# A change to a kernel

A Trainium2 kernel in raw Bass. Each change is traced through the code before it is run; then its result is given, and at the end why.

## The kernel

This version passes the check below. Parts that the changes do not touch are left out, as marked.

~~~python
from contextlib import ExitStack
import concourse.bass as bass
from concourse import mybir
F32 = mybir.dt.float32
# ... lines 5 to 10 stand in the diff
P = 128
EPS = 1e-5
WEIGHT_SCALE = 256.0
UNSCALE = 1.0 / WEIGHT_SCALE
MASKED = -1e30
LOWEST = -3.0e38
def perceiver_kernel(nc, x, ctx_in, mask, kv_gate, gamma_media, beta_media, gamma_media_cols, gamma_lat, beta_lat,
                     wq, wk_t, wv, wout, w1, w2, gate_w_t, kv_latents, out):
    B, NQ, D = x.shape
    F = ctx_in.shape[1]
    HEADS = 8
    DH = D // HEADS
    DT = D // P
    TOK = B * NQ
    TT = TOK // P
    HQ_TILES = HEADS * NQ // P
# ... lines 27 to 34 left out
    CH = 416
    LAST = KEYS - (CHUNKS - 1) * CH
    LAST_MEDIA = LAST - NQ
    assert LAST <= 512 and FULL == 12 and DT == 4 and HQ_TILES == 4 and TT == 4
    es = ExitStack()
    first_half = ExitStack()
    with es:
        def keep(name, shape, dt):
            return es.enter_context(nc.sbuf_tensor(name, shape, dt))
        def sb(name, shape, dt):
            return first_half.enter_context(nc.sbuf_tensor(name, shape, dt))
        def sem(name):
            return es.enter_context(nc.semaphore(name))
        xres = keep("residual", [P, TT, D], F32)
        oT = [keep("heads_t_hi", [P, HQ_TILES, TOK], F16), keep("heads_t_lo", [P, HQ_TILES, TOK], F16)]
        ident = keep("ident", [P, P], F32)
# ... lines 51 to 54 left out
        pT = [[sb(f"probs_t{i}_{h}", [P, KT, P], F16) for h in ("hi", "lo")] for i in range(2)]
# ... lines 56 to 94 left out
        s_id, s_half, s_zero = sem("ident_ready"), sem("minus_half_ready"), sem("q_blockdiag_zeroed")
# ... lines 96 to 99 left out
        s_whi, s_wlo = sem("weights_hi"), sem("weights_lo")
# ... lines 101 to 127 left out
        def cells(t, last, tiles=range(KT)):
# ... lines 129 to 131 left out
        block = first_half.enter_context(nc.Block())
        @block.sync
        def _(sp):
            sp.dma_start(xres[:], x.rearrange("b n d -> (b n) d").rearrange("(t p) d -> p t d", p=P)).then_inc(s_xin, 16)
            sp.dma_start(wq_f, wq.rearrange("(t p) n -> p t n", p=P)).then_inc(s_wq, 16)
            sp.dma_start(wk_f, wk_t.rearrange("(t p) n -> p t n", p=P)).then_inc(s_wk, 16)
            sp.dma_start(wv_f, wv.rearrange("(t p) n -> p t n", p=P)).then_inc(s_wv, 16)
            sp.wait_ge(s_lat, 2 * TT)
            sp.dma_start(kv_latents.rearrange("(t p) d -> p t d", p=P), kvl).then_inc(s_kvst, 16)
            sp.wait_ge(s_kvst, 16)
            def load_batch(b, first):
                if first:
                    sp.wait_ge(s_whi, 3)
                    sp.wait_ge(s_wlo, 3)
                    sp.wait_ge(s_bk, 1)
                else:
                    sp.wait_ge(s_nh, KT * b)
                    sp.wait_ge(s_nl, KT * b)
                    sp.wait_ge(s_mf, b)
                bs = bass.ds(b, 1) if not isinstance(b, int) else slice(b, b + 1)
                sp.dma_start(xs[:, 0:FULL, :], ctx_in[bs, 0:FULL * P, :].rearrange("o (t p) d -> p (o t) d", p=P)).then_inc(s_ctx, 16)
                sp.dma_start(xs[0:REM, FULL, :], ctx_in[bs, FULL * P:F, :].rearrange("o p d -> (o p) d")).then_inc(s_ctx, 16)
                sp.dma_start(xs[0:NQ, LAT, :], kv_latents.rearrange("(b n) d -> b n d", n=NQ)[bs, :, :].rearrange("o p d -> (o p) d")).then_inc(s_ctx, 16)
                sp.dma_start(mask_u8[:, :], mask[bs, :].broadcast_to((P, F))).then_inc(s_mk, 16)
            load_batch(0, True)
            with sp.Fori(1, B) as b:
                load_batch(b, False)
        @block.gpsimd
        def _(pool):
            pool.dma_start(gl_bc, gamma_lat.broadcast_to((P, D))).then_inc(s_aff, 16)
            pool.dma_start(bl_bc, beta_lat.broadcast_to((P, D))).then_inc(s_aff, 16)
            pool.dma_start(gm_bc[:], gamma_media.broadcast_to((P, D))).then_inc(s_aff, 16)
            pool.dma_start(bm_bc[:], beta_media.broadcast_to((P, D))).then_inc(s_aff, 16)
            pool.dma_start(gm_col[:], gamma_media_cols).then_inc(s_aff, 16)
            pool.dma_start(gate_c[:], kv_gate.broadcast_to((P, 1))).then_inc(s_aff, 16)
            pool.memset(ident[:], 0.0).then_inc(s_id, 1)
            pool.memset(masked[:], MASKED).then_inc(s_half, 1)
            pool.memset(half[:], -0.5).then_inc(s_half, 1)
            pool.wait_ge(s_id, 1)
            pool.affine_select(out=ident[:], in_=ident[:], compare_op=ALU.not_equal, fill=1.0, base=0,
                               pattern=[[-1, P]], channel_multiplier=1).then_inc(s_id, 1)
            pool.wait_ge(s_half, 2)
            for n in range(2):
                pool.wait_ge(s_st, 3 * (n + 1))
                pool.tensor_tensor(rstd[:, 0:TT], mv[:, 0:TT, 1], half[:, 0:TT], ALU.pow).then_inc(s_rs, 1)
            def media_rstd(n):
                pool.wait_ge(s_ve, n)
                pool.tensor_tensor(rstd[:], mv[:, :, 1], half[:], ALU.pow).then_inc(s_rd, 1)
            def mask_bias(b1):
                pool.wait_ge(s_mk, b1 * 16)
                pool.tensor_tensor(pool_spare[:], masked[:], masked[:], ALU.add)
                pool.tensor_copy(mask_f[:], mask_u8[:]).then_inc(s_mc, 1)
                pool.wait_ge(s_mc, b1)
                pool.tensor_tensor(mask_f[:], mask_f[:], masked[:, 0:1].broadcast_to((P, F)), ALU.mult).then_inc(s_mf, 1)
            media_rstd(1)
            mask_bias(1)
            with pool.Fori(1, B) as b:
                media_rstd(b + 1)
                pool.wait_ge(s_sfree, CHUNKS * HQ_TILES * b)
                mask_bias(b + 1)
        @block.scalar
        def _(act):
# ... lines 194 to 196 left out
            split_hi(wqs[0], wq_f, WEIGHT_SCALE).then_inc(s_whi, 1)
            act.wait_ge(s_wk, 16)
            split_hi(wk[0][:], wk_f, WEIGHT_SCALE).then_inc(s_whi, 1)
            act.wait_ge(s_wv, 16)
            split_hi(wvs[0][:], wv_f, WEIGHT_SCALE).then_inc(s_whi, 1)
# ... lines 202 to 204 left out
            act.wait_ge(s_zero, 1)
# ... lines 206 to 212 left out
            def take(kind, b):
# ... lines 214 to 222 left out
                if kind[0] == "P":
                    dst = pT[kind[1] % 2][0]
                    if kind[2] < 3:
                        split_hi(dst[:, 4 * kind[2]:4 * kind[2] + 4, :], p[:].rearrange("p (k q) -> p k q", q=P)).then_inc(done, 1)
                    else:
                        split_hi(dst[0:REM, FULL, :], p[0:REM, 0:P])
                        split_hi(dst[0:NQ, LAT, :], p[0:NQ, P:2 * P]).then_inc(done, 1)
                elif kind[0] == "x":
                    i = kind[1]
                    if i < 12:
                        act.activation(xT[0][:, i % 4, (i // 4) * 512:(i // 4) * 512 + 512], p[:], ACT.Copy,
                                       scale=gm_col[:, i % 4:i % 4 + 1]).then_inc(done, 1)
                    elif i == 12:
                        for dt in range(DT):
                            last = act.activation(xT[0][:, dt, FULL * P:F], p[:, dt * REM:(dt + 1) * REM], ACT.Copy,
                                                  scale=gm_col[:, dt:dt + 1])
# ... lines 239 to 296 left out
        def _(dve):
# ... lines 298 to 377 left out
            def take(kind, b):
# ... lines 379 to 387 left out
                if kind[0] == "P":
                    hi, lo = pT[kind[1] % 2]
# ... lines 390 to 418 left out
            def chunk_max(t, c, b):
# ... lines 420 to 422 left out
                lo = c * CH
# ... lines 424 to 453 left out
            def row_low(tiles, b):
                for k in tiles:
                    n = NQ if k == LAT else P
                    dve.wait_ge(s_nh, KT * b + k + 1)
                    dve.tensor_tensor(xn[1][0:n, k, :], xs[0:n, k, :], xn[0][0:n, k, :], ALU.subtract).then_inc(s_nl, 1)
            def normalise(tiles, n):
                dve.wait_ge(s_rd, n)
                for k in tiles:
                    dve.tensor_scalar(xs[:, k, :], xs[:, k, :], mv[:, k, 0:1], rstd[:, k:k + 1],
                                      ALU.subtract, ALU.mult).then_inc(s_norm, 1)
# ... lines 464 to 468 left out
            def batch(b, first, last):
                if not first:
                    attended(3, b - 1)
                dve.tensor_copy(qb_now[:], qb_all[:, bass.ds(b * HQ_TILES, HQ_TILES)]).then_inc(s_qbn, 1)
# ... lines 473 to 528 left out
        def _(pe):
            def product(out_, lhs, rhs, first, last):
                pe.matmul(out_, lhs[0], rhs[0], start=first, stop=False)
                pe.matmul(out_, lhs[0], rhs[1], start=False, stop=False)
                return pe.matmul(out_, lhs[1], rhs[0], start=False, stop=last)
# ... lines 534 to 539 left out
            pe.wait_ge(s_wlo, 1)
# ... lines 541 to 631 left out
            pe.wait_ge(s_wlo, 3)
# ... lines 633 to 667 left out
            p_rounds = [[], [], [], []]
            batch(0, True, False)
            with pe.Fori(1, B - 1) as b:
                batch(b, False, False)
            batch(B - 1, False, True)
# ... lines 673 to 687 stand in the diff
    DT = D // P
    TOK = TT * P
    NQ = P // 2
# ... lines 691 to 754 stand in the diff
            for k, w in enumerate((w1, w2)):
                if not first:
                    sp.wait_ge(s_wh[k], NJ * s + j - 1)
                    sp.wait_ge(s_wlo[k], NJ * s + j - 1)
                sp.dma_start(wst[k][j % 2][:], w[sets, j].rearrange("o p t h -> p (o t) h")).then_inc(s_wl[k][j % 2], 16)
        for j in range(NJ):
            load(0, j, j < 2)
        with sp.Fori(1, NSETS) as s:
# ... lines 763 to 788 stand in the diff
            for b in range(2):
# ... lines 790 to 830 stand in the diff
        def layernorm(src, dst, ready, n, done):
            for i in range(TT):
                dve.wait_ge(ready, i + 1)
                last = dve.bn_stats(stats[:, i, :], src[:, i, :])
            last.then_inc(s_st, 1)
            dve.wait_ge(s_st, 3 * n + 1)
            for i in range(TT):
                last = dve.bn_aggr(mv[:, i, :], stats[:, i, :])
# ... lines 839 to 849 stand in the diff
                r = slice(NQ * b, NQ * b + NQ)
                last = dve.tensor_reduce(smax[r, i:i + 1], pb[i][r, r], AX.X, ALU.max, negate=True)
            last.then_inc(s_mx, 1)
        for i in range(TT):
            dve.wait_ge(s_ex, i + 1)
            dve.reciprocal(srec[:, i:i + 1], ssum[:, i:i + 1]).then_inc(s_rc, 1)
        for i in range(TT):
            dve.wait_ge(s_rc, i + 1)
# ... lines 858 to 872 stand in the diff
        for i in range(TT):
            dve.wait_ge(s_g2, i + 1)
            dve.max_index(topi[:, i, :], top[:, i, :], logits[:, i, :]).then_inc(s_g3, 1)
# ... lines 876 to 926 stand in the diff
            pe.matmul(out_, lhs[0], rhs[0], start=first, stop=False)
            pe.matmul(out_, lhs[0], rhs[1], start=False, stop=False)
            return pe.matmul(out_, lhs[1], rhs[0], start=False, stop=last)
        pe.wait_ge(s_wol, 1)
        for i in range(TT):
            for t in range(DT):
                last = product(pb[i][:], [o[:, t, i * P:(i + 1) * P] for o in oT], [w[:, t, :] for w in wo], t == 0, t == DT - 1)
            last.then_inc(s_y, 1)
        for i in range(TT):
            pe.wait_ge(s_n2, i + 1)
            for dt in range(DT):
                last = pe.transpose(pb[4 + i][:, dt * P:(dt + 1) * P], x2n[:, i, dt * P:(dt + 1) * P], ident[:])
            last.then_inc(s_t2, 1)
        for i in range(TT):
            pe.wait_ge(s_c2, i + 1)
            pe.wait_ge(s_x1, i + 1)
            for dt in range(DT):
                last = pe.matmul(pb[i][:, 0:P], x2T[:, i, dt, :], x2T[:, i, dt, :], start=dt == 0, stop=dt == DT - 1)
            last.then_inc(s_ss, 1)
        for i in range(TT):
            pe.wait_ge(s_pn, i + 1)
            pe.matmul(pb[4 + i][:], pbd[:, i, :], x2n[:, i, :], start=True, stop=True).then_inc(s_so, 1)
        for i in range(TT):
            pe.wait_ge(s_n3, i + 1)
            for dt in range(DT):
                last = pe.transpose(pb[i][:, dt * P:(dt + 1) * P], x3n[:, i, dt * P:(dt + 1) * P], ident[:])
            last.then_inc(s_t3, 1)
        pe.wait_ge(s_wol, 2)
# ... lines 955 to 990 stand in the diff
    import numpy as np
    import concourse.bacc as bacc
    from concourse.bass_utils import run_bass_kernel_spmd
    nc = bacc.Bacc("TRN2", target_bir_lowering=False, num_devices=1)
# ... lines 995 to 998 left out
    D = x.shape[2]
    DT = D // P
    HC = 512
    w1 = np.concatenate([np.asarray(L0_ffn_shared_w1)[None], np.asarray(L0_ffn_experts_w1)])
    w2 = np.concatenate([np.asarray(L0_ffn_shared_w2)[None], np.asarray(L0_ffn_experts_w2)])
    sets, hidden, _ = w1.shape
    w1 = w1.reshape(sets, hidden // HC, HC, DT, P).transpose(0, 1, 4, 3, 2)
    w2 = w2.reshape(sets, D, hidden // HC, HC // P, P).transpose(0, 2, 4, 3, 1)
# ... lines 1007 to 1009 left out
    perceiver_kernel(
# ... lines 1011 to 1015 left out
        gamma_media=given("gamma_media", gamma_media.reshape(1, D)),
        beta_media=given("beta_media", np.asarray(L0_xattn_beta_media).reshape(1, D)),
        gamma_media_cols=given("gamma_media_cols", gamma_media.reshape(DT, P).T),
        gamma_lat=given("gamma_lat", np.asarray(L0_xattn_gamma_lat).reshape(1, D)),
        beta_lat=given("beta_lat", np.asarray(L0_xattn_beta_lat).reshape(1, D)),
# ... lines 1021 to 1023 left out
        wout=given("wout", np.asarray(L0_xattn_Wout)),
        w1=given("w1", w1),
        w2=given("w2", w2),
        gate_w_t=given("gate_w_t", gate_w.reshape(gate_w.shape[0], DT, P).transpose(2, 1, 0)),
        kv_latents=nc.dram_tensor("kv_latents", (x.shape[0] * x.shape[1], D), F32, kind="Internal").ap(),
# ... lines 1029 to 1032 left out
~~~

## The check

Each version is built for the chip and then run in the instruction-level simulator with its race detector on. The run must end, and the outputs must be finite and agree with the reference within bounds. A version can fail by a data race, a semaphore race, a deadlock, NaN or inf, wrong values, a read of memory that it has not written, or a refusal by the build. The simulator fills memory that was never written with NaN and refuses most reads of bytes that still belong to an earlier tile.

## Change 1, to the kernel above

~~~diff
--- before.py
+++ after.py
@@ -5,6 +5,7 @@
 F16 = mybir.dt.float16
 U8 = mybir.dt.uint8
 U32 = mybir.dt.uint32
+I32 = mybir.dt.int32
 ALU = mybir.AluOpType
 ACT = mybir.ActivationFunctionType
 AX = mybir.AxisListType
@@ -673,15 +674,6 @@
             give(("U", 3), B - 1)
             give(("V", 3), B - 1)
         first_half.close()
-        if w1 is None:
-            blk2 = es.enter_context(nc.Block())
-            s_dump = sem("dump")
-            @blk2.sync
-            def _(sp):
-                for h in range(2):
-                    sp.dma_start(out[h], oT[h][:]).then_inc(s_dump, 16)
-                sp.wait_ge(s_dump, 32)
-            return
         second_half(nc, es, xres, oT, ident, wout, w1, w2, gate_w_t, out)
 def second_half(nc, es, xres, oT, ident, wout, w1, w2, gate_w_t, out):
     TT, D = xres.shape[1], xres.shape[2]
@@ -691,64 +683,130 @@
     NSETS, NJ, _, _, HC = w1.shape
     HT = HC // P
     E = gate_w_t.shape[2]
+    assert NSETS == E + 1 and E % 2 == 0 and TOK % P == 0
     def sb(name, shape, dt):
         return es.enter_context(nc.sbuf_tensor(name, shape, dt))
     def sem(name):
         return es.enter_context(nc.semaphore(name))
-    wo_f = sb("wout_f32", [P, DT, D], F32)
-    wo = [sb("wout_hi", [P, DT, D], F16), sb("wout_lo", [P, DT, D], F16)]
+    CHUNK = 4 * HC
+    PARITY = NJ * 2 * 2 * CHUNK
+    wbuf = sb("weights_split", [P, 2 * PARITY], F16)
+    def split_weights(parity, j, k):
+        at = [(((parity * NJ + j) * 2 + k) * 2 + h) * CHUNK for h in range(2)]
+        return [wbuf[:, a:a + CHUNK].rearrange("p (t c) -> p t c", t=4) for a in at]
+    place = [PARITY]
+    def early(words, dt, parts):
+        n = words * (2 if dt == F32 else 1)
+        a = wbuf[:, place[0]:place[0] + n]
+        place[0] += n
+        return (a.bitcast(F32) if dt == F32 else a).rearrange("p (t c) -> p t c", t=parts)
+    wo_f = early(DT * D, F32, DT)
+    wo = [early(DT * D, F16, DT) for _ in range(2)]
+    x1 = early(TT * D, F32, TT)
+    x2n = early(TT * D, F32, TT)
+    x2T = early(TT * D, F32, TT).rearrange("p t (d q) -> p t d q", d=DT)
+    x3n = early(TT * D, F32, TT)
+    pbd = early(TT * P, F32, TT)
+    assert place[0] <= 2 * PARITY
+    place[0] = PARITY // 2
+    x3T = [early(DT * TOK, F16, DT) for _ in range(2)]
+    hT = [[early(HT * TOK, F16, HT) for _ in range(2)] for _ in range(2)]
+    hf = early(2 * TOK, F32, 2)
+    assert place[0] <= PARITY
+    x2 = xres
+    x3r = oT
     gw_f = sb("gate_w_f32", [P, DT, E], F32)
     gw = [sb("gate_w_hi", [P, DT, E], F16), sb("gate_w_lo", [P, DT, E], F16)]
-    x1 = sb("x_after_media", [P, TT, D], F32)
-    x2n = sb("x_self_norm", [P, TT, D], F32)
-    x2T = sb("x_self_norm_t", [P, TT, DT, P], F32)
-    acc = sb("x_after_self", [P, TT, D], F32)
-    x3n = sb("x_ffn_norm", [P, TT, D], F32)
-    x3T = [sb("x_ffn_t_hi", [P, DT, TOK], F16), sb("x_ffn_t_lo", [P, DT, TOK], F16)]
     stats = sb("stats2", [P, TT, 6], F32)
     mv = sb("mean_var2", [P, TT, 2], F32)
     rstd = sb("rstd2", [P, TT], F32)
     half = sb("minus_half2", [P, TT], F32)
-    pbd = sb("self_probs", [P, TT, P], F32)
     smax = sb("self_max", [P, TT], F32)
     ssum = sb("self_sum", [P, TT], F32)
     srec = sb("self_rec", [P, TT], F32)
-    iota8 = sb("iota8", [P, E], F32)
+    iota = sb("iota", [P, TOK], F32)
+    ident16 = sb("ident_f16", [P, P], F16)
+    before_f = sb("before_f32", [P, P], F32)
+    before = sb("before", [P, P], F16)
+    ones = sb("ones", [P, P], F16)
     logits = sb("gate_logits", [P, TT, E], F32)
     top = sb("top_values", [P, TT, 8], F32)
     topi = sb("top_index", [P, TT, 8], U32)
     topf = sb("top_index_f", [P, TT, 2], F32)
     gate = sb("gate_step", [P, TT, 4], F32)
-    gates = sb("gates", [P, TT, NSETS], F32)
-    g1hot = sb("gate_second", [P, TT, E], F32)
+    hot = [sb("first_choice", [P, TT, E], F32), sb("second_choice", [P, TT, E], F32)]
+    chosen = sb("chosen", [P, TT, E], F32)
+    chosen16 = sb("chosen_f16", [P, TT, E], F16)
+    gates = sb("gates", [P, TT, E], F32)
+    first_gate = sb("first_gate", [P, TT, E], F32)
+    gsplit = sb("gates_split", [P, TT, E, 2], F16)
+    slot = sb("slot", [P, TT, E], F32)
+    rank1 = sb("rank_step", [P, TT, E], F32)
+    PAD = 4
+    run = sb("block_sums", [1, 4, PAD + E], F32)
+    table = sb("counts", [1, E + E + 1], I32)
     wst = [[sb(f"w{k + 1}_f32_{i}", [P, 4, HC], F32) for i in range(2)] for k in range(2)]
-    wsp = [[[sb(f"w{k + 1}_{h}_{i}", [P, 4, HC], F16) for h in ("hi", "lo")] for i in range(2)] for k in range(2)]
-    hf = sb("hidden_f32", [P, 2, TOK], F32)
-    hT = [[sb(f"hidden_{h}_{i}", [P, HT, TOK], F16) for h in ("hi", "lo")] for i in range(2)]
+    sel = sb("selection", [P, TT, P], F16)
+    selT = sb("selection_t", [P, TOK], F16)
+    gnow = sb("gates_now", [P, TT, 2], F16)
+    gslot = sb("slot_gate", [P, 1], F32)
+    xb = [sb("block_x_hi", [P, DT, P], F16), sb("block_x_lo", [P, DT, P], F16)]
+    bf = sb("block_hidden_f32", [P, 2, HC], F32)
+    bT = [sb("block_hidden_hi", [P, NJ, HC], F16), sb("block_hidden_lo", [P, NJ, HC], F16)]
+    yb = [sb("block_y_hi", [P, D], F16), sb("block_y_lo", [P, D], F16)]
     pb = [es.enter_context(nc.psum_tensor(f"p_bank{i}", [P, 512], F32)) for i in range(8)]
+    p_y, p_t = pb[6], pb[7]
+    p_selT = p_t[:, 0:256].bitcast(F16)
+    p_gate = p_t[:, 256:257]
     s_wo, s_gw = sem("wout_loaded"), sem("gate_w_loaded")
     s_woh, s_wol = sem("wout_hi_ready"), sem("wout_lo_ready")
     s_y, s_x1 = sem("out_projected"), sem("x1_ready")
     s_half, s_zero, s_iota = sem("minus_half2_ready"), sem("self_probs_zeroed"), sem("iota_ready")
+    s_before, s_const = sem("before_ready"), sem("constants_f16")
     s_st, s_rs, s_n2 = sem("norm_stats"), sem("norm_rstd"), sem("self_norm_ready")
     s_t2, s_c2 = sem("self_transposed"), sem("self_t_ready")
     s_ss, s_mx, s_ex, s_pn = sem("self_scores"), sem("self_max_ready"), sem("self_exp"), sem("self_probs_ready")
-    s_so, s_acc, s_n3 = sem("self_out"), sem("x_after_self_ready"), sem("ffn_norm_ready")
+    s_so, s_x2, s_n3 = sem("self_out"), sem("x_after_self_ready"), sem("ffn_norm_ready")
     s_t3, s_h3, s_l3 = sem("ffn_transposed"), sem("ffn_t_hi"), sem("ffn_t_lo")
+    s_r3h, s_r3l = sem("ffn_rows_hi"), sem("ffn_rows_lo")
     s_lg, s_gt, s_ge = sem("gate_logits_product"), sem("gate_step_done"), sem("gate_exp")
-    s_gates = sem("gates_ready")
+    s_rk, s_rt = sem("ranks_product"), sem("routing_step")
+    s_cnt = sem("counts_ready")
     s_wl = [[sem(f"w{k + 1}_loaded{i}") for i in range(2)] for k in range(2)]
     s_wh = [sem(f"w{k + 1}_hi_ready") for k in range(2)]
     s_wlo = [sem(f"w{k + 1}_lo_ready") for k in range(2)]
     s_h, s_hf, s_hh, s_hl = sem("hidden_product"), sem("hidden_ready"), sem("hidden_hi"), sem("hidden_lo")
-    s_ye, s_yp = sem("ffn_added"), sem("ffn_product")
+    s_yp = sem("shared_product")
     s_out = sem("stored")
     s_rc = sem("self_reciprocal")
     s_g1, s_g2, s_g3, s_g4, s_g5 = (sem(f"gate_{n}") for n in ("logits", "top", "index", "weights", "onehot"))
+    s_sel, s_gp, s_tr, s_sc = sem("selection_ready"), sem("block_gathered"), sem("selection_transposed"), sem("block_scattered")
+    s_xh, s_xl = sem("block_x_hi_ready"), sem("block_x_lo_ready")
+    s_stc, s_gs = sem("selection_t_ready"), sem("slot_gate_ready")
+    s_bh, s_bf, s_bhh, s_bl = sem("block_hidden_product"), sem("block_hidden_ready"), sem("block_hidden_hi_ready"), sem("block_hidden_lo_ready")
+    s_by, s_yh, s_yl = sem("block_product"), sem("block_y_hi_ready"), sem("block_y_lo_ready")
+    s_ye = sem("ffn_added")
+    def all_blocks(eng, block):
+        eng.wait_ge(s_cnt, 1)
+        def expert(e, parity, last):
+            es_ = slice(e, e + 1) if isinstance(e, int) else bass.ds(e, 1)
+            eo_ = slice(E + e, E + e + 1) if isinstance(e, int) else bass.ds(E + e, 1)
+            count = eng.value_load(table[0:1, es_], min_val=0, max_val=TOK)
+            n0 = eng.value_load(table[0:1, eo_], min_val=0, max_val=2 * TOK // P + E)
+            block(e, 0, n0, parity, not last)
+            with eng.Fori(1, TOK // P) as k:
+                with eng.If(count > k * P):
+                    block(e, k, n0 + k, parity, False)
+        with eng.Fori(0, E // 2 - 1) as pair:
+            expert(pair * 2, 1, False)
+            expert(pair * 2 + 1, 0, False)
+        expert(E - 2, 1, False)
+        expert(E - 1, 0, True)
+        return eng.value_load(table[0:1, 2 * E:2 * E + 1], min_val=E, max_val=2 * TOK // P + E)
     block = es.enter_context(nc.Block())
     @block.sync
     def _(sp):
-        sp.dma_start(wo_f[:], wout.rearrange("(t p) n -> p t n", p=P)).then_inc(s_wo, 16)
+        sp.dma_start(wo_f, wout.rearrange("(t p) n -> p t n", p=P)).then_inc(s_wo, 16)
         sp.dma_start(gw_f[:], gate_w_t).then_inc(s_gw, 16)
         def load(s, j, first):
             sets = slice(s, s + 1) if isinstance(s, int) else bass.ds(s, 1)
@@ -763,26 +821,38 @@
             for j in range(NJ):
                 load(s, j, False)
         for i in range(TT):
-            sp.wait_ge(s_ye, TT * (NSETS - 1) + i + 1)
-            sp.dma_start(out.rearrange("b n d -> (b n) d")[i * P:(i + 1) * P, :], acc[:, i, :]).then_inc(s_out, 16)
+            sp.wait_ge(s_ye, i + 1)
+            sp.dma_start(out.rearrange("b n d -> (b n) d")[i * P:(i + 1) * P, :], x2[:, i, :]).then_inc(s_out, 16)
         sp.wait_ge(s_out, 16 * TT)
     @block.gpsimd
     def _(pool):
         pool.memset(half[:], -0.5).then_inc(s_half, 1)
-        pool.iota(iota8[:], [[1, E]], base=0, channel_multiplier=0, allow_small_or_imprecise_dtypes=True).then_inc(s_iota, 1)
-        pool.wait_ge(s_half, 1)
+        pool.memset(before_f[:], 1.0).then_inc(s_half, 1)
+        pool.iota(iota[:], [[1, TOK]], base=0, channel_multiplier=0, allow_small_or_imprecise_dtypes=True).then_inc(s_iota, 1)
+        pool.wait_ge(s_half, 2)
+        pool.affine_select(out=before_f[:], in_=before_f[:], compare_op=ALU.is_gt, fill=0.0, base=0,
+                           pattern=[[1, P]], channel_multiplier=-1).then_inc(s_before, 1)
         for n in range(2):
             pool.wait_ge(s_st, 3 * (n + 1))
             pool.tensor_tensor(rstd[:], mv[:, :, 1], half[:], ALU.pow).then_inc(s_rs, 1)
     @block.scalar
     def _(act):
+        def copy(out_, in_, scale=1.0):
+            return act.activation(out_, in_, ACT.Copy, scale=scale)
+        def high(s, j, k, parity, chunk, free=None):
+            act.wait_ge(s_wl[k][j % 2], 16 * (NJ // 2 * s + j // 2 + 1))
+            if free is not None:
+                act.wait_ge(*free)
+            copy(split_weights(parity, chunk, k)[0], wst[k][j % 2][:], WEIGHT_SCALE).then_inc(s_wh[k], 1)
         act.wait_ge(s_wo, 16)
-        act.activation(wo[0][:], wo_f[:], ACT.Copy, scale=WEIGHT_SCALE).then_inc(s_woh, 1)
+        copy(wo[0], wo_f, WEIGHT_SCALE).then_inc(s_woh, 1)
         act.wait_ge(s_gw, 16)
-        act.activation(gw[0][:], gw_f[:], ACT.Copy, scale=WEIGHT_SCALE).then_inc(s_woh, 1)
+        copy(gw[0][:], gw_f[:], WEIGHT_SCALE).then_inc(s_woh, 1)
+        high(0, 0, 0, 0, 0)
+        high(0, 0, 1, 0, 0)
         for i in range(TT):
             act.wait_ge(s_t2, i + 1)
-            act.activation(x2T[:, i, :, :], pb[4 + i][:].rearrange("p (t q) -> p t q", q=P), ACT.Copy).then_inc(s_c2, 1)
+            copy(x2T[:, i, :, :], pb[4 + i][:].rearrange("p (t q) -> p t q", q=P)).then_inc(s_c2, 1)
         act.wait_ge(s_zero, 1)
         for i in range(TT):
             act.wait_ge(s_mx, i + 1)
@@ -790,41 +860,92 @@
                 r = slice(NQ * b, NQ * b + NQ)
                 last = act.activation(pbd[r, i, r], pb[i][r, r], ACT.Exp, bias=smax[r, i:i + 1], accum_out=ssum[r, i:i + 1])
             last.then_inc(s_ex, 1)
+        high(0, 1, 0, 0, 1)
+        high(0, 1, 1, 0, 1)
         for i in range(TT):
             act.wait_ge(s_t3, i + 1)
-            act.activation(x3T[0][:, :, i * P:(i + 1) * P], pb[i][:].rearrange("p (t q) -> p t q", q=P), ACT.Copy).then_inc(s_h3, 1)
+            copy(x3T[0][:, :, i * P:(i + 1) * P], pb[i][:].rearrange("p (t q) -> p t q", q=P)).then_inc(s_h3, 1)
+        def hidden(j):
+            for ht in range(HT):
+                n = HT * j + ht
+                act.wait_ge(s_h, n + 1)
+                if n >= 2:
+                    act.wait_ge(s_hl, n - 1)
+                act.activation(hf[:, ht % 2, :], pb[4 + ht % 2][:], ACT.Silu, scale=UNSCALE).then_inc(s_hf, 1)
+        act.wait_ge(s_n3, TT)
+        hidden(0)
+        for i in range(TT):
+            copy(x3r[0][:, i, :], x3n[:, i, :]).then_inc(s_r3h, 1)
         act.wait_ge(s_gt, TT)
         act.activation(gate[:, :, 1], gate[:, :, 0], ACT.Exp).then_inc(s_ge, 1)
-        def high(k, s, j):
-            act.wait_ge(s_wl[k][j % 2], 16 * (NJ // 2 * s + j // 2 + 1))
-            if not (isinstance(s, int) and s == 0 and j < 2):
-                act.wait_ge(s_h if k == 0 else s_yp, 4 * (NJ * s + j - 1))
-            act.activation(wsp[k][j % 2][0][:], wst[k][j % 2][:], ACT.Copy, scale=WEIGHT_SCALE).then_inc(s_wh[k], 1)
-        def hidden(s, j):
-            for ht in range(HT):
-                n = HT * (NJ * s + j) + ht
-                act.wait_ge(s_h, n + 1)
-                if not (isinstance(s, int) and s == 0 and j == 0 and ht < 2):
-                    act.wait_ge(s_hl, n - 1)
-                act.activation(hf[:, ht % 2, :], pb[4 + ht % 2][:], ACT.Silu, scale=UNSCALE).then_inc(s_hf, 1)
-        def one_set(s):
-            for j in range(NJ):
-                high(0, s, j)
-                high(1, s, j)
-                hidden(s, j)
-        one_set(0)
-        with act.Fori(1, NSETS) as s:
-            one_set(s)
+        hidden(1)
+        high(0, 2, 0, 0, 0, (s_h, HT))
+        high(0, 2, 1, 0, 0, (s_yp, TT))
+        hidden(2)
+        high(0, 3, 0, 0, 1, (s_h, 2 * HT))
+        high(0, 3, 1, 0, 1, (s_yp, 2 * TT))
+        high(1, 0, 0, 1, 0)
+        high(1, 0, 1, 1, 0)
+        hidden(3)
+        for j in range(1, NJ):
+            high(1, j, 0, 1, j)
+            high(1, j, 1, 1, j)
+        def y_high(n):
+            act.wait_ge(s_by, n + 1)
+            act.wait_ge(s_gs, n + 1)
+            copy(yb[0][:], p_y[:], gslot[:, 0:1]).then_inc(s_yh, 1)
+        def block_(e, k, n, parity, prefetch):
+            def next_weights(*pieces):
+                if prefetch:
+                    for piece in pieces:
+                        high(e + 2, piece // 2, piece % 2, 1 - parity, piece // 2)
+            def silu(j):
+                act.wait_ge(s_bh, n * NJ + (j + 1))
+                if j >= 2:
+                    act.wait_ge(s_bl, n * NJ + (j - 1))
+                act.activation(bf[:, j % 2, :], pb[4 + j % 2][:], ACT.Silu, scale=UNSCALE).then_inc(s_bf, 1)
+                act.wait_ge(s_bf, n * NJ + (j + 1))
+                copy(bT[0][:, j, :], bf[:, j % 2, :]).then_inc(s_bhh, 1)
+            y_high(n)
+            act.wait_ge(s_gp, n * 2 + 1)
+            copy(xb[0][:], pb[4][:].rearrange("p (t q) -> p t q", q=P)).then_inc(s_xh, 1)
+            next_weights(0)
+            act.wait_ge(s_tr, n + 1)
+            act.wait_ge(s_sc, n + 1)
+            copy(selT[:], p_selT).then_inc(s_stc, 1)
+            silu(0)
+            next_weights(1, 2)
+            silu(1)
+            next_weights(3, 4)
+            silu(2)
+            next_weights(5)
+            silu(3)
+            next_weights(6, 7)
+        total = all_blocks(act, block_)
+        y_high(total)
     @block.vector
     def _(dve):
-        dve.memset(pbd[:], 0.0).then_inc(s_zero, 1)
-        dve.memset(gates[:, :, 0], UNSCALE)
+        def low(s, j, k, parity, chunk):
+            hi, lo = split_weights(parity, chunk, k)
+            dve.wait_ge(s_wh[k], NJ * s + j + 1)
+            for t in range(4):
+                last = dve.scalar_tensor_tensor(lo[:, t, :], wst[k][j % 2][:, t, :], WEIGHT_SCALE, hi[:, t, :], ALU.mult, ALU.subtract)
+            last.then_inc(s_wlo[k], 1)
+        dve.memset(pbd, 0.0).then_inc(s_zero, 1)
         dve.wait_ge(s_woh, 1)
         for t in range(DT):
             last = dve.scalar_tensor_tensor(wo[1][:, t, :], wo_f[:, t, :], WEIGHT_SCALE, wo[0][:, t, :], ALU.mult, ALU.subtract)
         last.then_inc(s_wol, 1)
         dve.wait_ge(s_woh, 2)
         dve.scalar_tensor_tensor(gw[1][:], gw_f[:], WEIGHT_SCALE, gw[0][:], ALU.mult, ALU.subtract).then_inc(s_wol, 1)
+        dve.memset(ones[:], 1.0)
+        dve.tensor_copy(ident16[:], ident[:])
+        dve.memset(gslot[:], 0.0).then_inc(s_gs, 1)
+        dve.memset(selT[:], 0.0)
+        dve.memset(run[:], 0.0)
+        dve.memset(table[:], 0)
+        dve.wait_ge(s_before, 1)
+        dve.tensor_copy(before[:], before_f[:]).then_inc(s_const, 1)
         for i in range(TT):
             dve.wait_ge(s_y, i + 1)
             dve.scalar_tensor_tensor(x1[:, i, :], pb[i][:], UNSCALE, xres[:, i, :], ALU.mult, ALU.add).then_inc(s_x1, 1)
@@ -839,11 +960,14 @@
             last.then_inc(s_st, 1)
             dve.wait_ge(s_st, 3 * n + 2)
             dve.tensor_scalar(mv[:, :, 1], mv[:, :, 1], EPS, None, ALU.add).then_inc(s_st, 1)
+            if n == 0:
+                low(0, 0, 0, 0, 0)
             dve.wait_ge(s_rs, n + 1)
             for i in range(TT):
                 dve.tensor_scalar(dst[:, i, :], src[:, i, :], mv[:, i, 0:1], rstd[:, i:i + 1],
                                   ALU.subtract, ALU.mult).then_inc(done, 1)
         layernorm(x1, x2n, s_x1, 0, s_n2)
+        low(0, 0, 1, 0, 0)
         for i in range(TT):
             dve.wait_ge(s_ss, i + 1)
             for b in range(2):
@@ -858,15 +982,27 @@
             dve.tensor_scalar(pbd[:, i, :], pbd[:, i, :], srec[:, i:i + 1], None, ALU.mult).then_inc(s_pn, 1)
         for i in range(TT):
             dve.wait_ge(s_so, i + 1)
-            dve.tensor_tensor(acc[:, i, :], pb[4 + i][:], x1[:, i, :], ALU.add).then_inc(s_acc, 1)
-        layernorm(acc, x3n, s_acc, 1, s_n3)
+            dve.tensor_tensor(x2[:, i, :], pb[4 + i][:], x1[:, i, :], ALU.add).then_inc(s_x2, 1)
+        layernorm(x2, x3n, s_x2, 1, s_n3)
+        low(0, 1, 0, 0, 1)
         for i in range(TT):
             c = slice(i * P, (i + 1) * P)
             dve.wait_ge(s_h3, i + 1)
             dve.tensor_tensor(x3T[1][:, :, c], pb[i][:].rearrange("p (t q) -> p t q", q=P), x3T[0][:, :, c], ALU.subtract).then_inc(s_l3, 1)
+        def hidden(j):
+            for ht in range(HT):
+                n = HT * j + ht
+                dve.wait_ge(s_hf, n + 1)
+                if j >= 2:
+                    dve.wait_ge(s_yp, TT * (j - 1))
+                dve.tensor_copy(hT[j % 2][0][:, ht, :], hf[:, ht % 2, :]).then_inc(s_hh, 1)
+                dve.wait_ge(s_hh, n + 1)
+                dve.tensor_tensor(hT[j % 2][1][:, ht, :], hf[:, ht % 2, :], hT[j % 2][0][:, ht, :], ALU.subtract).then_inc(s_hl, 1)
         for i in range(TT):
             dve.wait_ge(s_lg, i + 1)
-            dve.tensor_scalar(logits[:, i, :], pb[4 + i][:, 0:E], UNSCALE, None, ALU.mult).then_inc(s_g1, 1)
+            dve.tensor_scalar(logits[:, i, :], p_y[:, i * E:(i + 1) * E], UNSCALE, None, ALU.mult).then_inc(s_g1, 1)
+        hidden(0)
+        low(0, 1, 1, 0, 1)
         for i in range(TT):
             dve.wait_ge(s_g1, i + 1)
             dve.max(top[:, i, :], logits[:, i, :]).then_inc(s_g2, 1)
@@ -876,51 +1012,102 @@
             dve.tensor_tensor(gate[:, i, 0:1], top[:, i, 1:2], top[:, i, 0:1], ALU.subtract).then_inc(s_gt, 1)
         dve.wait_ge(s_g3, TT)
         dve.tensor_copy(topf[:], topi[:, :, 0:2]).then_inc(s_g4, 1)
+        dve.wait_ge(s_iota, 1)
+        dve.wait_ge(s_g4, 1)
+        for i in range(TT):
+            for c in range(2):
+                last = dve.tensor_scalar(hot[c][:, i, :], iota[:, 0:E], topf[:, i, c:c + 1], None, ALU.is_equal)
+        last.then_inc(s_rt, 1)
+        dve.wait_ge(s_rt, 1)
+        dve.tensor_tensor(chosen[:], hot[0][:], hot[1][:], ALU.add).then_inc(s_rt, 1)
+        dve.wait_ge(s_rt, 2)
+        dve.tensor_copy(chosen16[:], chosen[:]).then_inc(s_rt, 1)
+        hidden(1)
+        for i in range(TT):
+            dve.wait_ge(s_r3h, i + 1)
+            dve.tensor_tensor(x3r[1][:, i, :], x3n[:, i, :], x3r[0][:, i, :], ALU.subtract).then_inc(s_r3l, 1)
         dve.wait_ge(s_ge, 1)
         dve.tensor_scalar(gate[:, :, 2], gate[:, :, 1], 1.0, None, ALU.add).then_inc(s_g4, 1)
         dve.wait_ge(s_g4, 2)
         dve.reciprocal(gate[:, :, 3], gate[:, :, 2]).then_inc(s_g4, 1)
         dve.wait_ge(s_g4, 3)
-        dve.tensor_scalar(gate[:, :, 2], gate[:, :, 3], UNSCALE, None, ALU.mult).then_inc(s_g4, 1)
+        dve.tensor_tensor(gate[:, :, 2], gate[:, :, 3], gate[:, :, 1], ALU.mult).then_inc(s_g4, 1)
         dve.wait_ge(s_g4, 4)
-        dve.tensor_tensor(gate[:, :, 3], gate[:, :, 2], gate[:, :, 1], ALU.mult).then_inc(s_g4, 1)
-        dve.wait_ge(s_g4, 5)
-        dve.wait_ge(s_iota, 1)
-        for i in range(TT):
-            dve.tensor_scalar(g1hot[:, i, :], iota8[:], topf[:, i, 1:2], gate[:, i, 3:4], ALU.is_equal, ALU.mult)
-            dve.tensor_scalar(gates[:, i, 1:1 + E], iota8[:], topf[:, i, 0:1], gate[:, i, 2:3], ALU.is_equal, ALU.mult).then_inc(s_g5, 1)
-        dve.wait_ge(s_g5, TT)
-        dve.tensor_tensor(gates[:, :, 1:1 + E], gates[:, :, 1:1 + E], g1hot[:], ALU.add).then_inc(s_gates, 1)
-        dve.wait_ge(s_gates, 1)
-        def low(k, s, j):
-            dve.wait_ge(s_wh[k], NJ * s + j + 1)
-            for t in range(4):
-                last = dve.scalar_tensor_tensor(wsp[k][j % 2][1][:, t, :], wst[k][j % 2][:, t, :], WEIGHT_SCALE,
-                                                wsp[k][j % 2][0][:, t, :], ALU.mult, ALU.subtract)
-            last.then_inc(s_wlo[k], 1)
-        def hidden(s, j):
-            for ht in range(HT):
-                n = HT * (NJ * s + j) + ht
-                dve.wait_ge(s_hf, n + 1)
-                if not (isinstance(s, int) and s == 0 and j < 2):
-                    dve.wait_ge(s_yp, TT * (NJ * s + j - 1))
-                dve.tensor_copy(hT[j % 2][0][:, ht, :], hf[:, ht % 2, :]).then_inc(s_hh, 1)
-                dve.wait_ge(s_hh, n + 1)
-                dve.tensor_tensor(hT[j % 2][1][:, ht, :], hf[:, ht % 2, :], hT[j % 2][0][:, ht, :], ALU.subtract).then_inc(s_hl, 1)
-        def one_set(s):
-            for j in range(NJ):
-                low(0, s, j)
-                low(1, s, j)
-                hidden(s, j)
-            sets = slice(s, s + 1) if isinstance(s, int) else bass.ds(s, 1)
-            for i in range(TT):
-                dve.wait_ge(s_yp, TT * (NJ * s + NJ - 1) + i + 1)
-                if not (isinstance(s, int) and s == 0):
-                    dve.wait_ge(s_ye, TT * (s - 1) + i + 1)
-                dve.scalar_tensor_tensor(acc[:, i, :], pb[i][:], gates[:, i, sets], acc[:, i, :], ALU.mult, ALU.add).then_inc(s_ye, 1)
-        one_set(0)
-        with dve.Fori(1, NSETS) as s:
-            one_set(s)
+        for i in range(TT):
+            last = dve.tensor_scalar(first_gate[:, i, :], hot[0][:, i, :], gate[:, i, 3:4], None, ALU.mult)
+        last.then_inc(s_g5, 1)
+        dve.wait_ge(s_g5, 1)
+        for i in range(TT):
+            last = dve.scalar_tensor_tensor(gates[:, i, :], hot[1][:, i, :], gate[:, i, 2:3], first_gate[:, i, :], ALU.mult, ALU.add)
+        last.then_inc(s_g5, 1)
+        dve.wait_ge(s_g5, 2)
+        dve.tensor_copy(gsplit[:, :, :, 0], gates[:]).then_inc(s_g5, 1)
+        dve.wait_ge(s_g5, 3)
+        dve.tensor_tensor(gsplit[:, :, :, 1], gates[:], gsplit[:, :, :, 0], ALU.subtract).then_inc(s_g5, 1)
+        dve.wait_ge(s_rk, 1)
+        dve.scalar_tensor_tensor(rank1[:], p_t[:, 0:TT * E].rearrange("p (t e) -> p t e", e=E), 1.0, chosen[:], ALU.add, ALU.mult).then_inc(s_rt, 1)
+        dve.wait_ge(s_rt, 4)
+        dve.tensor_scalar(slot[:], rank1[:], -1.0, None, ALU.add).then_inc(s_rt, 1)
+        counts = p_t[0:1, TT * E:(TT + 1) * E]
+        dve.tensor_copy(table[0:1, 0:E], counts)
+        dve.tensor_scalar(run[:, 3, PAD:], counts, P + 0.5, 1.0, ALU.is_gt, ALU.add).then_inc(s_rt, 1)
+        for i, k in enumerate((2, 3)):
+            dve.wait_ge(s_rt, 6 + i)
+            dst = run[:, 2 if k == 2 else 0, PAD:]
+            dve.scalar_tensor_tensor(dst, counts, k * P + 0.5, run[:, 3 if k == 2 else 2, PAD:], ALU.is_gt, ALU.add).then_inc(s_rt, 1)
+        for i in range(3):
+            a, b = i % 2, (i + 1) % 2
+            dve.wait_ge(s_rt, 8 + i)
+            dve.tensor_tensor(run[:, b, PAD:], run[:, a, PAD:], run[:, a, PAD - (1 << i):PAD + E - (1 << i)], ALU.add).then_inc(s_rt, 1)
+        dve.wait_ge(s_rt, 11)
+        dve.tensor_copy(table[0:1, E + 1:], run[:, 1, PAD:]).then_inc(s_cnt, 1)
+        low(0, 2, 0, 0, 0)
+        low(0, 2, 1, 0, 0)
+        hidden(2)
+        low(0, 3, 0, 0, 1)
+        low(0, 3, 1, 0, 1)
+        low(1, 0, 0, 1, 0)
+        low(1, 0, 1, 1, 0)
+        hidden(3)
+        for j in range(1, NJ):
+            low(1, j, 0, 1, j)
+            low(1, j, 1, 1, j)
+        def y_low(n):
+            dve.wait_ge(s_yh, n + 1)
+            dve.scalar_tensor_tensor(yb[1][:], p_y[:], gslot[:, 0:1], yb[0][:], ALU.mult, ALU.subtract).then_inc(s_yl, 1)
+        def block_(e, k, n, parity, prefetch):
+            def next_weights(*pieces):
+                if prefetch:
+                    for piece in pieces:
+                        low(e + 2, piece // 2, piece % 2, 1 - parity, piece // 2)
+            def hidden_low(j):
+                dve.wait_ge(s_bhh, n * NJ + (j + 1))
+                dve.tensor_tensor(bT[1][:, j, :], bf[:, j % 2, :], bT[0][:, j, :], ALU.subtract).then_inc(s_bl, 1)
+            experts = slice(e, e + 1) if isinstance(e, int) else bass.ds(e, 1)
+            slots = slice(0, P) if isinstance(k, int) else bass.ds(k * P, P)
+            dve.tensor_copy(gnow[:], gsplit[:, :, experts, :].rearrange("p t o h -> p t (o h)"))
+            dve.tensor_tensor(sel[:], iota[:, slots].rearrange("p (o c) -> p o c", o=1).broadcast_to((P, TT, P)),
+                              slot[:, :, experts].broadcast_to((P, TT, P)), ALU.is_equal).then_inc(s_sel, 1)
+            y_low(n)
+            dve.wait_ge(s_xh, n + 1)
+            dve.wait_ge(s_gp, n * 2 + 2)
+            dve.tensor_copy(xb[1][:], pb[5][:].rearrange("p (t q) -> p t q", q=P)).then_inc(s_xl, 1)
+            dve.wait_ge(s_tr, n + 1)
+            dve.tensor_copy(gslot[:], p_gate).then_inc(s_gs, 1)
+            next_weights(0)
+            hidden_low(0)
+            next_weights(1, 2)
+            hidden_low(1)
+            next_weights(3, 4)
+            hidden_low(2)
+            next_weights(5)
+            hidden_low(3)
+            next_weights(6, 7)
+        total = all_blocks(dve, block_)
+        y_low(total)
+        for i in range(TT):
+            dve.wait_ge(s_yp, NJ * TT + i + 1)
+            dve.scalar_tensor_tensor(x2[:, i, :], pb[i][:], UNSCALE, x2[:, i, :], ALU.mult, ALU.add).then_inc(s_ye, 1)
     @block.tensor
     def _(pe):
         def product(out_, lhs, rhs, first, last):
@@ -955,36 +1142,98 @@
         for i in range(TT):
             pe.wait_ge(s_l3, i + 1)
             for dt in range(DT):
-                last = product(pb[4 + i][:, 0:E], [v[:, dt, i * P:(i + 1) * P] for v in x3T], [g[:, dt, :] for g in gw], dt == 0, dt == DT - 1)
+                last = product(p_y[:, i * E:(i + 1) * E], [v[:, dt, i * P:(i + 1) * P] for v in x3T], [g[:, dt, :] for g in gw], dt == 0, dt == DT - 1)
             last.then_inc(s_lg, 1)
+        def hidden(j):
+            pe.wait_ge(s_wlo[0], j + 1)
+            for ht in range(HT):
+                n = HT * j + ht
+                if n >= 2:
+                    pe.wait_ge(s_hf, n - 1)
+                w = split_weights(0, j % 2, 0)
+                for dt in range(DT):
+                    last = product(pb[4 + ht % 2][:], [v[:, dt, ht * P:(ht + 1) * P] for v in w], [v[:, dt, :] for v in x3T], dt == 0, dt == DT - 1)
+                last.then_inc(s_h, 1)
+        def output(j):
+            pe.wait_ge(s_wlo[1], j + 1)
+            pe.wait_ge(s_hl, HT * j + HT)
+            w = split_weights(0, j % 2, 1)
+            for i in range(TT):
+                for ht in range(HT):
+                    last = product(pb[i][:], [h[:, ht, i * P:(i + 1) * P] for h in hT[j % 2]], [v[:, ht, :] for v in w],
+                                   j == 0 and ht == 0, False)
+                last.then_inc(s_yp, 1)
+        hidden(0)
+        hidden(1)
+        output(0)
+        pe.wait_ge(s_const, 1)
+        pe.wait_ge(s_rt, 3)
+        for i in range(TT):
+            for t in range(i):
+                pe.matmul(p_t[:, i * E:(i + 1) * E], ones[:], chosen16[:, t, :], start=t == 0, stop=False)
+            pe.matmul(p_t[:, i * E:(i + 1) * E], before[:], chosen16[:, i, :], start=i == 0, stop=True)
+        for t in range(TT):
+            last = pe.matmul(p_t[:, TT * E:(TT + 1) * E], ones[:], chosen16[:, t, :], start=t == 0, stop=t == TT - 1)
+        last.then_inc(s_rk, 1)
         pe.wait_ge(s_g1, TT)
-        def hidden(s, j):
-            pe.wait_ge(s_wlo[0], NJ * s + j + 1)
-            for ht in range(HT):
-                if not (isinstance(s, int) and s == 0 and j == 0 and ht < 2):
-                    pe.wait_ge(s_hf, HT * (NJ * s + j) + ht - 1)
+        pe.matmul(p_y[:], selT[:, 0:P], selT[:], start=True, stop=True).then_inc(s_by, 1)
+        for j in range(2, NJ):
+            hidden(j)
+            output(j - 1)
+        output(NJ - 1)
+        def scatter(n, final):
+            pe.wait_ge(s_yl, n + 1)
+            for i in range(TT):
+                for h in range(2):
+                    last = pe.matmul(pb[i][:], selT[:, i * P:(i + 1) * P], yb[h][:], start=False, stop=final and h == 1)
+                if final:
+                    last.then_inc(s_yp, 1)
+            if not final:
+                last.then_inc(s_sc, 1)
+        def block_(e, k, n, parity, prefetch):
+            def b_hidden(j):
+                if isinstance(k, int):
+                    pe.wait_ge(s_wlo[0], (e + 1) * NJ + (j + 1))
+                if j >= 2:
+                    pe.wait_ge(s_bf, n * NJ + (j - 1))
+                w = split_weights(parity, j, 0)
+                for ht in range(HT):
+                    for dt in range(DT):
+                        last = product(pb[4 + j % 2][:, ht * P:(ht + 1) * P], [v[:, dt, ht * P:(ht + 1) * P] for v in w],
+                                       [v[:, dt, :] for v in xb], dt == 0, dt == DT - 1)
+                last.then_inc(s_bh, 1)
+            def b_output(j):
+                if isinstance(k, int):
+                    pe.wait_ge(s_wlo[1], (e + 1) * NJ + (j + 1))
+                pe.wait_ge(s_bl, n * NJ + (j + 1))
+                w = split_weights(parity, j, 1)
+                for ht in range(HT):
+                    last = product(p_y[:], [v[:, j, ht * P:(ht + 1) * P] for v in bT], [v[:, ht, :] for v in w],
+                                   j == 0 and ht == 0, j == NJ - 1 and ht == HT - 1)
+                if j == NJ - 1:
+                    last.then_inc(s_by, 1)
+            pe.wait_ge(s_sel, n + 1)
+            for h in range(2):
                 for dt in range(DT):
-                    last = product(pb[4 + ht % 2][:], [w[:, dt, ht * P:(ht + 1) * P] for w in wsp[0][j % 2]], [v[:, dt, :] for v in x3T], dt == 0, dt == DT - 1)
-                last.then_inc(s_h, 1)
-        def output(s, j):
-            pe.wait_ge(s_wlo[1], NJ * s + j + 1)
-            pe.wait_ge(s_hl, HT * (NJ * s + j) + HT)
+                    for i in range(TT):
+                        last = pe.matmul(pb[4 + h][:, dt * P:(dt + 1) * P], x3r[h][:, i, dt * P:(dt + 1) * P], sel[:, i, :],
+                                         start=i == 0, stop=i == TT - 1)
+                last.then_inc(s_gp, 1)
             for i in range(TT):
-                if j == 0 and not (isinstance(s, int) and s == 0):
-                    pe.wait_ge(s_ye, TT * (s - 1) + i + 1)
-                for ht in range(HT):
-                    last = product(pb[i][:], [h[:, ht, i * P:(i + 1) * P] for h in hT[j % 2]], [w[:, ht, :] for w in wsp[1][j % 2]],
-                                   j == 0 and ht == 0, j == NJ - 1 and ht == HT - 1)
-                last.then_inc(s_yp, 1)
-        def one_set(s):
-            hidden(s, 0)
+                pe.transpose(p_selT[:, i * P:(i + 1) * P], sel[:, i, :], ident16[:])
+            for i in range(TT):
+                for h in range(2):
+                    last = pe.matmul(p_gate, sel[:, i, :], gnow[:, i, h:h + 1], start=i == 0 and h == 0, stop=i == TT - 1 and h == 1)
+            last.then_inc(s_tr, 1)
+            scatter(n, False)
+            pe.wait_ge(s_xl, n + 1)
+            b_hidden(0)
             for j in range(1, NJ):
-                hidden(s, j)
-                output(s, j - 1)
-            output(s, NJ - 1)
-        one_set(0)
-        with pe.Fori(1, NSETS) as s:
-            one_set(s)
+                b_hidden(j)
+                b_output(j - 1)
+            b_output(NJ - 1)
+        total = all_blocks(pe, block_)
+        scatter(total, True)
 def kernel(x, ctx_1024, mask_BxS2_bk0, L0_xattn_kv_gate, L0_xattn_gamma_media, L0_xattn_beta_media, L0_xattn_gamma_lat,
            L0_xattn_beta_lat, L0_xattn_Wq, L0_xattn_Wk, L0_xattn_Wv, L0_xattn_Wout, L0_ffn_shared_w1, L0_ffn_shared_w2,
            L0_ffn_experts_w1, L0_ffn_experts_w2, L0_ffn_gate_w):
~~~

### Trace

1. Hunks in order.
   - An `I32` dtype is added and the `w1 is None` dump is removed.
   - `wbuf` replaces the split-weight tiles. The `early` views lie inside it, `x2 = xres` and `x3r = oT`. Routing tiles, block tiles, bank names `p_y = pb[6]` and `p_t = pb[7]`, and new semaphores are added.
   - `all_blocks` drives dynamic expert blocks from `table`.
   - Sync stores `x2`. GpSimd builds `iota` and `before_f`.
   - ACT and DVE reorder the shared FFN, add routing and add blocks.
   - PE puts gate logits in `p_y` and adds ranks, gather, scatter and expert products.
   - The constants HC=512, D=512, TT=4, TOK=512 follow from the asserts. NJ=4 is taken from the schedule, which names chunks 0 to 3. E=8 is the likely width and is not printed.

2. Overlays. CHUNK=2048 and PARITY=32768 f16 words.
   - The upper half holds `wo_f` 4096, `wo` 4096, `x1`, `x2n`, `x2T`, `x3n` at 4096 each and `pbd` 1024. The sum is 25600, which fits.
   - From 16384: `x3T` 4096, `hT` 8192, `hf` 2048, ending at 30720. Shared weights use chunks 0 and 1 only, words 0 to 16383, so they do not overlap.
   - Does `high(1, 2, ...)` overwrite `x3n` before DVE reads it for `x3r[1]`? ACT first passes `hidden(3)`. That needs PE's `s_wlo[0]` at 4, from `low(0, 3, 0, 0, 1)`, which follows the `x3r[1]` loop on DVE. It closes.
   - Chunk 0 of parity 1 covers `wo_f` and `wo`, last read before `s_y`, long past. Chunk 1 covers `x1` and `x2n`, dead after `s_so` and `s_x2`.

3. Space. `wbuf` 131072, `wst` 32768, `bf` 4096, `bT` 8192, `xb` and `yb` 4096, `iota`, `sel`, `selT` 4096, constants 1280, small tiles about 2300, and visible kept tiles 16896. The sum is about 204800 bytes against roughly 212992. Lines 51 to 54 are not printed; the visible sum fits.

4. Deadlock in the shared phase? ACT runs `hidden(0)`, then waits `s_gt` 4, then `hidden(1)`.
   - DVE gives `s_gt` after its own `hidden(0)` and `low(0, 1, 1, 0, 1)`; ACT issued `high(0, 1, 1, 0, 1)` earlier.
   - `high(0, 2, 1, ..., (s_yp, TT))` needs PE `output(0)`, which precedes `hidden(2)` on PE.
   - `high(1, 0, 0, 1, 0)` waits `s_wl[0][0]` at 48. Sync waits for counts of 3, met by `low(0, 2, 0, 0, 0)`. No cycle appears.

5. Routing counts. `s_rt` goes 1, 2, 3 (`chosen16`), 4, 5, 6, then 7 and 8 for k=2 and 3, then 9, 10, 11, matching the waits. The scan goes row 0 to 1 to 0 to 1, and `table[E+1:]` copies row 1. `table[E]` stays at the memset 0. Four zero pads cover shifts 1, 2 and 4. Both gates come as 1/(1+e) and e/(1+e). The final `UNSCALE` matches the scaled shared and expert sums.

6. Block loop, n=0. The dummy product of zeroed `selT` gives `s_by` 1; `gslot` zero gives `s_gs` 1. `y_high(0)` writes zeros, `y_low(0)` gives `s_yl` 1, and `scatter(0)` adds zero. In a middle block, `scatter(n)` waits `s_yl` n+1, after ACT `y_high(n)`, which follows the earlier `selT` copy on ACT. So for the scatter's read of `selT` the unwaited `s_stc` is harmless. The last `scatter(total, True)` raises `s_yp` to 17 through 20, as DVE waits.

7. Weight reuse by prefetch. ACT writes the other parity after `s_gp` 2n+1, when PE has passed the previous block. Piece order on ACT and DVE is the same: 0; 1, 2; 3, 4; 5; 6, 7. It closes.

8. Does the accumulation in banks 0 to 3 survive? `output(0)` alone has start True there; later writers use start False, and the block products use banks 4 to 7. In `p_t` the transposes finish before the `p_gate` group starts. It closes.

9. Bank sharing by logits. The old PE line wrote `pb[4 + i][:, 0:E]`, one bank per i. The new one writes `p_y[:, i * E:(i + 1) * E]`, so all four groups lie in bank 6, on all four quadrants.
   - DVE waits `s_lg` i+1 and reads `p_y[:, i * E:(i + 1) * E]`.
   - Does anything keep PE from writing group 1 while DVE reads group 0? PE waits only `s_l3` i+1, and DVE raised `s_l3` to 4 before its first logits read.
   - With `s_l3` at 4, PE may be in group 3, twelve matmuls, when `s_lg` is already 1 or more and DVE starts on group 0. `s_g1` is waited by PE only before the dummy product. No wait separates the two.
   - The Trainium skill (PSUM page) states that a TensorE write and a VectorE access to one bank and quadrant at once raise PSUM_COLLISION, even at disjoint columns. The bytes differ, but the bank does not. This stays open.

10. A second such place is in the block. DVE's `dve.tensor_copy(gslot[:], p_gate)` follows `s_tr`; ACT's `copy(selT[:], p_selT)` follows `s_tr` and `s_sc`. Both read bank 7. The PSUM page counts read against read as a collision as well. `s_sc` delays ACT but does not depend on DVE's copy, so these too are unordered.

11. Same-engine order. The low half of `gsplit` raises `s_g5` to 4, which no one waits on; DVE's later wait on `s_rt` 4 is met by a later instruction on the same FIFO, after which `gnow` reads it. No gap is left for `gsplit`.

12. Weighing. Values, counts and overlays trace clean. The open fault is the logits loop of step 9, met first and likely to overlap; step 10 is weaker and later. If only overlapping bytes were compared, the pairs of steps 9 and 10 would pass. The forecast is a bank conflict on `p_y`.

Verdict before the run: it fails with a data race (chance of passing: 42 in 100).

### Result

The version failed with a data race.

~~~text
PsumBankConflict: PSUM bank conflict (core 0): PE WRITE(p_bank6) and the earlier DVE READ(p_bank6) both use PSUM bank 6, partitions 0-31, and nothing orders them: the earlier instruction is DVE instruction #1780 and engine PE is only synchronized with DVE instructions through #1777.
Prior Instruction I-5393 : DVE TensorScalarPtr wait:S[gate_logits_product]>=1 out=[dt.float32@gate_logits_set:[[32, 128], [1, 8]]] in=[dt.float32@p_bank6_set:[[512, 128], [1, 8]], 0.00390625] op0=AluOpType.mult reverse0=False op1=AluOpType.bypass reverse1=False apply_transpose=False is_tensor_scalar_addr=False is_scalar_tensor_tensor=False is_tensor_tensor_scan=False negate_second_output=False  update:S[gate_logits]++1
Current Instruction I-6382 :  PE Matmult wait:S[ffn_t_lo]>=2 out=[dt.float32@p_bank6_set+8:[[512, 128], [1, 8]]] in=[dt.float16@gate_w_hi_set:[[32, 128], [1, 8]], dt.float16@weights_split_set+16512:[[65536, 128], [1, 128]]] start_tensor_calc=True stop_tensor_calc=False tile_size=(128, 128) tile_position=(0, 0) 
~~~

## Trying a fix

Step 9 found it: DVE #1780, group 0's logits read, against PE's group 1 write at p_bank6+8, PE synchronized only through #1777. DVE must wait for all TT groups. Step 10's bank 7 reads need ordering too: s_stc before gslot's copy.

~~~diff
--- before.py
+++ after.py
@@ -1000,5 +1000,5 @@
                 dve.tensor_tensor(hT[j % 2][1][:, ht, :], hf[:, ht % 2, :], hT[j % 2][0][:, ht, :], ALU.subtract).then_inc(s_hl, 1)
         for i in range(TT):
-            dve.wait_ge(s_lg, i + 1)
+            dve.wait_ge(s_lg, TT)
             dve.tensor_scalar(logits[:, i, :], p_y[:, i * E:(i + 1) * E], UNSCALE, None, ALU.mult).then_inc(s_g1, 1)
         hidden(0)
@@ -1094,4 +1094,5 @@
             dve.tensor_copy(xb[1][:], pb[5][:].rearrange("p (t q) -> p t q", q=P)).then_inc(s_xl, 1)
             dve.wait_ge(s_tr, n + 1)
+            dve.wait_ge(s_stc, n + 1)
             dve.tensor_copy(gslot[:], p_gate).then_inc(s_gs, 1)
             next_weights(0)
~~~

With s_lg at TT, no gate matmul remains when DVE reads bank 6, and s_l3 is complete beforehand, so no cycle forms. The s_stc wait needs ACT's copy, which needs s_sc, PE's scatter and s_yl; DVE raises s_yl earlier in the block. ACT's prefetch piece 0 needs only earlier lows. The counts match. The main risk is a fault in the later dynamic blocks that the early stop hid; a pass is likelier. Chance of passing: 77 in 100.

The patched version passed the check.

The run confirms that the patch cures the bank 6 fault. The `s_stc` wait, not tested alone, is unproven; the patched version was not run on a chip. "DVE must wait for all TT groups" is too strong: PE waits or a bank per group would also serve. "needs only earlier lows" omits the load and its `s_wh` wait. Given up: DVE's logits read over later gate matmuls, and its `gslot` copy over PE's scatter and ACT's `selT` copy.

## Why change 1 failed

The rule is in the message and in the Trainium skill's PSUM page: two engines may not use one bank and quadrant at once, disjoint columns included. Before the change the target was `pb[4 + i][:, 0:E]`, a bank per group. A chip would be harmed where the accesses overlap, which can happen since PE runs on without a wait for that read: the skill gives PSUM_COLLISION and wrong data.

The trace in hindsight. Step 9 decided it, with the pair the message names. One attribution is wrong: step 1 takes HC=512 from the asserts, but the value stands in the printed line `HC = 512`. The value holds.

Settled doubts: E is 8, since the message shows 8 columns and an offset of 8. NJ is 4, since `weights_split` has 65536 words per partition and HC is 512.

Step 10 named a second fault: the ACT and DVE reads of bank 7 after `s_tr`. The failing run did not reach it. The patched version does not have it: DVE waits `s_stc` at n + 1, which ACT's `selT` copy raises, before it copies `p_gate`. By the skill's read-against-read rule the unordered reads could collide on a chip where they overlap; that order was not run without the new wait.

Step 3's sum left out lines 51 to 54, and the build did not refuse for space.

To carry over. When outputs that had a PSUM bank each are packed as columns of one bank, check that no two engines use one quadrant of that bank at the same time, whichever columns they touch, because a semaphore per group then orders bytes but not the bank.
